# A change to a kernel

A Trainium2 kernel in raw Bass. Each change is traced through the code before it is run; then its result is given, and at the end why.

## The inputs

From the reference program:

~~~python
kernel_name = 'mk_conv_preact_d1_conv_nchw256_efd0a5'
_drawn_inputs = setup_inputs
def setup_inputs(seed: int = 0):
    np.random.seed(seed)
    _w = jnp.asarray
    def _rec_inputs():
        import jax
        import jax.numpy as jnp
        _gk = jax.random.key(seed)
        x = -0.0003957 + 1 * jax.random.normal(jax.random.fold_in(_gk, 1), (16, 256, 56, 56), jnp.float32)
        return x
    x = _rec_inputs()
    def _L0_conv_setup():
        import jax, jax.numpy as jnp
        import numpy as np
        OFFSETS8 = ((0, 1), (0, -1), (1, 0), (-1, 0), (1, 1), (1, -1), (-1, 1), (-1, -1))
        DIRS = 8
        key = jax.random.key(seed)
        k1, k2, k3, k4 = jax.random.split(key, 4)
        B, C, H, W = (16, 256, 56, 56)
        x = jax.random.normal(k1, (B, C, H, W), dtype=jnp.float32)
        dw_weight = jax.random.normal(k2, (C, 1, 3, 3), dtype=jnp.float32) * 0.1
        pw_weight = jax.random.normal(k3, (DIRS * C, C), dtype=jnp.float32) * 0.05
        pw_bias = jax.random.normal(k4, (DIRS * C,), dtype=jnp.float32) * 0.01
        return {'x': x, 'dw_weight': dw_weight, 'pw_weight': pw_weight, 'pw_bias': pw_bias}
    _L0_conv_all = _L0_conv_setup()
    _L0_conv_in = {k: v for k, v in _L0_conv_all.items() if k in ('dw_weight', 'pw_weight', 'pw_bias', )}
    del _L0_conv_all
    return {
        "x": x,
        "L0_conv_dw_weight": _L0_conv_in["dw_weight"],
        "L0_conv_pw_weight": _L0_conv_in["pw_weight"],
        "L0_conv_pw_bias": _L0_conv_in["pw_bias"],
    }
def setup_inputs(seed=0):
    import zlib
    import numpy as np
    out = dict(_drawn_inputs(seed))
    spreads = {}
    factors = {}
    for name, (base, spread) in spreads.items():
        noise = np.random.default_rng([zlib.crc32(name.encode()), seed]).standard_normal(out[name].shape)
        drawn = base * np.exp(spread * noise) if base else spread * noise
        out[name] = jnp.asarray(drawn.astype(out[name].dtype))
    for name, factor in factors.items():
        out[name] = (out[name] * factor).astype(out[name].dtype)
    return out
~~~

## The kernel

This version passes the check below. Parts that the changes do not touch are left out, as marked.

~~~python
import concourse.bass as bass
from concourse import mybir
from contextlib import ExitStack
import itertools
def preact_directional_conv(nc, x, pw_t, pw_b, dw, out):
    F32, F32R = mybir.dt.float32, mybir.dt.float32r
    ALU, ACT, AX = mybir.AluOpType, mybir.ActivationFunctionType, mybir.AxisListType
    P = 128
    B, C, H, W = x.shape
    HALVES = C // P
    DIRS = 8
    ROWS = 8
    TILES = H // ROWS
    PX = ROWS * W
    HP, WP = H + 2, W + 2
    TR = ROWS + 2
    PLANE = HP * WP
    GROUP = 8
    EPS = 1e-5
    STEPS = 2 * TILES
    BODIES = B // 2
    BANK = 512
    SLICES = 2
    SROWS = H // SLICES
    UP, DOWN, NEG = 0, 4, slice(1, 4)
    PAIRS = ((1, 5), (2, 6), (3, 7), (0, 4))
    GX_ROW = (1, 0, 2)
    NP = len(PAIRS)
    UNITS = HALVES * NP
    TAPS = 9
    CENTER = TAPS // 2
    TAPS_DVE = tuple(t for t in range(TAPS) if t != CENTER)
    NT = len(TAPS_DVE)
    CSTEPS = TILES
    SINGLE = CSTEPS - 1
    XROWS = 2 * TR
    H_SLOT = (0, 1, 2, 3, 0, 1, 2, 3, 1, 0, 2, 1, 3, 2)
    H_SLOTS = 4
    FIELD_AT = (0, 1, 2, 3, 1, 2, 3)
    FIELD_FRESH = (0, 4)
    GXR, GXW = 4 * ROWS + 2, W + 1
    GYR, GYW = 4 * ROWS + 1, W
    assert len(FIELD_AT) == TILES and len(H_SLOT) == STEPS
    UNITS_BODY = STEPS * UNITS
    MAP_GROUPS = 3
    CONV_BANK = 2 * MAP_GROUPS
    GROUPS = [q % MAP_GROUPS for q in range(UNITS_BODY - 4)] + [0, 1, 0, 2]
# ... lines 48 to 54 left out
    out_dst = out.rearrange("b (g p) h w -> b p g (h w)", p=P)
    x_all, out_all = x.rearrange("b c h w -> b c (h w)"), out.rearrange("b c h w -> b c (h w)")
    ctx = ExitStack()
    with ctx:
        def sb(name, shape, dt=F32):
            return ctx.enter_context(nc.sbuf_tensor(name, shape, dt))
        def sem(name):
            return ctx.enter_context(nc.semaphore(name))
        def window(base, dims):
            return bass.AP(base.tensor, base.offset, [list(base.ap[0])] + [list(d) for d in dims])
        xpad_t = [sb(f"xpad{i}", [P, HALVES * PLANE]) for i in range(2)]
        xpad = [t[:].rearrange("p (g r c) -> p g r c", g=HALVES, c=WP) for t in xpad_t]
        xn = [sb(f"xn{i}", [P, XROWS, WP]) for i in range(2)]
        hid = sb("hid", [P, 2, PX])
        hhi = sb("hhi", [P, H_SLOTS, 2, PX], F32R)
        hlo = sb("hlo", [P, H_SLOTS, 2, PX], F32R)
        acc = [sb(f"acc{i}", [P, HALVES, 2, 2, PX]) for i in range(2)]
        products = sb("products", [P, 5, 2, PX])
        GX_ALL = HALVES * GXR * GXW
        fields = sb("fields", [P, GX_ALL + HALVES * GYR * GYW])
        gx = fields[:, 0:GX_ALL].rearrange("p (g r c) -> p g r c", g=HALVES, c=GXW)
        gy = fields[:, GX_ALL:].rearrange("p (g r c) -> p g r c", g=HALVES, c=GYW)
        first = fields[:, 0:HALVES * H * W]
        first = first.rearrange("p (g c r w) -> p g c r w", g=HALVES, c=SLICES, w=W)
        w_raw = xpad_t[1][:, 0:HALVES * DIRS * C].rearrange("p (k m) -> p k m", k=HALVES)
        w_hi = sb("w_hi", [P, HALVES, DIRS * C], F32R)
        w_lo = sb("w_lo", [P, HALVES, DIRS * C], F32R)
        dw_f = sb("dw_f", [P, HALVES, 9])
        pb_f = sb("pb_f", [P, HALVES, DIRS])
        zeros = sb("zeros", [P, 2, WP])
        neg_half = sb("neg_half", [P, HALVES])
        spare = [sb(f"spare{i}", [P, 1]) for i in range(2)]
        squares_out = sb("squares_out", [P, SROWS, W], mybir.dt.bfloat16)
        part_sums = sb("part_sums", [P, HALVES, SLICES])
        part_neg = sb("part_neg", [P, HALVES, SLICES])
# ... lines 90 to 103 left out
        psum = ctx.enter_context(nc.psum_tensor("psum", [P, 8, BANK], F32))
        def rows_of(par, g, c):
            return xpad[par][:, g, 1 + c * SROWS:1 + (c + 1) * SROWS, 1:W + 1]
        def conv_of(n, c):
            b = 2 if isinstance(n, int) and c == 1 else CONV_BANK
            return psum[:, b:b + 2, 0:PX]
        def maps(q):
            b = 2 * GROUPS[q % UNITS_BODY]
            return psum[:, b:b + 2, 0:PX]
# ... lines 113 to 115 left out
        def step_of(c):
            ip, s = (c // CSTEPS) % 2, c % CSTEPS
            return ip, s, s % 2, 2 * (s // 2)
        def pair_of(nl):
            t = nl % TILES
            return (nl // TILES) * TPAIRS + t // 2, 2 * (t // 2), 1 if t == TILES - 1 else 2
        def left_of(j):
            return sum(1 for i in range(j % 2, j + 1, 2) if i % TPAIRS != TPAIRS - 1)
        def sums_of(nl):
            return acc[pair_of(nl)[0] % 2][:, :, :, nl % TILES % 2, :]
        def h_part(h, t, nl, kk):
            base = nl - t
            if t == TILES - 1:
                return h[:, H_SLOT[base + SINGLE], kk, :]
            return h[:, H_SLOT[base + 2 * (t // 2) + kk], t % 2, :]
        weights_in = sem("weights_in")
        small_in = sem("small_in")
        first_in = [[sem(f"first_in{g}{c}") for c in range(SLICES)] for g in range(HALVES)]
        x_in = [[sem(f"x_in{i}{g}") for g in range(HALVES)] for i in range(2)]
        laid = [sem(f"laid{i}") for i in range(2)]
        left_sent = [sem(f"left_sent{i}") for i in range(2)]
        all_sent = [sem(f"all_sent{i}") for i in range(2)]
        consts = sem("consts")
        pb_sum = sem("pb_sum")
        w_sum = sem("w_sum")
# ... lines 141 to 143 left out
        measure = sem("measure")
# ... lines 145 to 147 left out
        field_s = sem("field_s")
# ... lines 149 to 156 left out
        scaled_s = sem("scaled_s")
        prod_s = sem("prod_s")
        added_s = sem("added_s")
        sends = sem("sends")
        fold_s = sem("fold_s")
        ADDS = NP - 1
        PROD0, ADD0, SENT0 = UNITS, ADDS, 16
        TPAIRS = (TILES + 1) // 2
        HALF_STEPS = 2 * SLICES + 2
        MEASURES = HALVES * HALF_STEPS
        STAT = 10
        SCALES = 3
        CONSTS = 5
        PB_SUMS = 5
        FIRST = SLICES + 2 + 2 * (SLICES - 1)
        XN_OF = tuple(2 * HALVES - 1 if s == SINGLE else 2 if s < 2 else 1 for s in range(CSTEPS))
        START_OF = tuple(HALVES if s == SINGLE else 1 for s in range(CSTEPS))
        TAPS_OF = tuple(HALVES * NT if s == SINGLE else NT for s in range(CSTEPS))
        def upto(table, b0, c):
            return b0 * sum(table) + ((c // CSTEPS) * sum(table) + sum(table[:c % CSTEPS]))
        GELU_AT, START_AT, HHI_AT, NORM_AT = 0, 1, 2, 7
        WRAP_AT = (4, 3)
        MEASURE_AT = ((0, 3), (0, 5), (0, 6), (1, 3), (1, 4), (1, 5), (1, 6), (2, 3), (2, 4), (2, 5), (2, 6), (2, 7))
        STATS_TILE = 3
        assert len(MEASURE_AT) == MEASURES
        block = ctx.enter_context(nc.Block())
        def loop(engine, body):
            with engine.Fori(0, BODIES - 1) as i:
                body(i * STEPS, i * 2, False)
            body((BODIES - 1) * STEPS, (BODIES - 1) * 2, True)
        @block.sync
        def _(sp):
            def load_image(b, par):
                for g in range(HALVES):
                    sp.dma_start(xpad[par][:, g, 1:H + 1, 1:W + 1], x_src[b, g]).then_inc(x_in[par][g], 16)
            for g in range(HALVES):
                for c in range(SLICES):
                    sp.dma_start(first[:, g, c], x_src[0, g, :, c * SROWS:(c + 1) * SROWS, :]).then_inc(
                        first_in[g][c], 16)
            sp.dma_start(dw_f[:], dw.rearrange("(g p) t -> p g t", p=P)).then_inc(small_in, 16)
            sp.dma_start(pb_f[:], pw_b).then_inc(small_in, 16)
            sp.dma_start(w_raw, pw_t.rearrange("(k p) m -> p k m", p=P)).then_inc(weights_in, 16)
            sp.wait_ge(w_lo_s, 1)
            load_image(1, 1)
            def body(n0, b0, last):
                for nl in range(STEPS):
                    t, par = nl % TILES, (nl // TILES) % 2
                    if t == 0:
                        sp.wait_ge(field_s, n0 * 2 + (2 * nl + 4))
                        sp.dma_start(out_all[b0 + par], x_all[b0 + par]).then_inc(laid[par], 16)
                    if t == TILES - 2 and not last:
                        sp.wait_ge(field_s, n0 * 2 + (2 * nl + 4))
                        load_image(b0 + par + 2, par)
            loop(sp, body)
            for i in range(2):
                sp.wait_ge(all_sent[i], 16 * BODIES * TPAIRS + SENT0)
        @block.gpsimd
        def _(pool):
            nc.gpsimd.memset(neg_half[:], -0.5).then_inc(consts, 1)
            nc.gpsimd.memset(zeros[:], 0.0).then_inc(consts, 1)
            nc.gpsimd.memset(moments[:], 0.0).then_inc(consts, 1)
            for i in range(2):
                nc.gpsimd.memset(xn[i][:], 0.0).then_inc(consts, 1)
            pool.sem_inc(added_s, ADD0)
            pool.wait_ge(consts, CONSTS)
            for i in range(2):
                pool.dma_start(spare[i][:], zeros[:, 0, 0:1]).then_inc(all_sent[i], SENT0)
            for c in range(SLICES):
                pool.wait_ge(first_in[0][c], 16)
                nc.gpsimd.tensor_copy(rows_of(0, 0, c), first[:, 0, c]).then_inc(x_in[0][0], 16 // SLICES)
            def norm_scales(j, par):
                pool.wait_ge(stat, j * STAT + STAT)
                nc.gpsimd.tensor_tensor(rstd[par][:], var_eps[:], neg_half[:], ALU.pow).then_inc(scales, 1)
                pool.wait_ge(scales, j * SCALES + 1)
                nc.gpsimd.tensor_tensor(shift[par][:], mean_b[:, 0:3:2], rstd[par][:], ALU.mult).then_inc(scales, 1)
                nc.gpsimd.tensor_tensor(bias[par][:], pb_f[:], window(rstd[par][:], [[1, HALVES], [0, DIRS]]),
                                        ALU.mult).then_inc(scales, 1)
            def split_h(n, c):
                pool.wait_ge(hhi_s, n + (c + 1))
                slot = H_SLOT[c % STEPS]
                nc.gpsimd.tensor_tensor(hlo[:, slot], hid[:], hhi[:, slot].bitcast(F32),
                                        ALU.subtract).then_inc(hlo_s, 1)
            def differences(b0, nl):
                t, ip = nl % TILES, (nl // TILES) % 2
                if t == 0:
                    pool.wait_ge(wraps, b0 * 4 + (nl // TILES) * 4 + 4)
                lo = 0 if t in FIELD_FRESH else 1
                v, r, f = xpad[ip], t * ROWS, FIELD_AT[t] * ROWS
                nc.gpsimd.tensor_tensor(gx[:, :, f + 2 * lo:f + TR, :], v[:, :, r + 2 * lo:r + TR, 1:WP],
                                        v[:, :, r + 2 * lo:r + TR, 0:WP - 1], ALU.subtract).then_inc(field_s, 1)
                nc.gpsimd.tensor_tensor(gy[:, :, f + lo:f + ROWS + 1, :], v[:, :, r + lo + 1:r + TR, 1:W + 1],
                                        v[:, :, r + lo:r + ROWS + 1, 1:W + 1], ALU.subtract).then_inc(field_s, 1)
            def add_pair(n0, nl, k):
                pool.wait_ge(prod_s, n0 * UNITS + (nl * UNITS + (k + 1) * HALVES + PROD0))
                if k > 1:
                    pool.wait_ge(added_s, n0 * ADDS + (nl * ADDS + k - 1 + ADD0))
                if k == 1:
                    a, p = sums_of(nl)[:, 1], products[:, 0]
                else:
                    a = sums_of(nl).rearrange("p g s x -> p (g s) x")
                    p = products[:, 2 * k - 3:2 * k - 1].rearrange("p g s x -> p (g s) x")
                nc.gpsimd.tensor_tensor(a, a, p, ALU.add).then_inc(added_s, 1)
            def send(b0, nl, sign, done):
                j, t, width = pair_of(nl)
                pool.sem_inc(sends, 1)
                a = acc[j % 2][:, :, sign, 0:width, :].rearrange("p g t x -> p g (t x)")
                pool.dma_start(out_dst[b0 + nl // TILES, :, :, t * PX:(t + width) * PX], a,
                               accum_op=ALU.add).then_inc(done, 16)
            def send_left(n0, b0, nl):
                j, t, width = pair_of(nl)
                if t == 0:
                    pool.wait_ge(laid[nl // TILES], b0 * 8 + 16)
                pool.wait_ge(added_s, n0 * ADDS + ((nl + 1) * ADDS + ADD0))
                send(b0, nl, 0, left_sent[j % 2])
            def send_right(b0, nl):
                j = pair_of(nl)[0]
                pool.wait_ge(left_sent[j % 2], b0 * (8 * left_of(2 * TPAIRS - 2 + j % 2)) + 16 * left_of(j))
                send(b0, nl, 1, all_sent[j % 2])
            def send_single(n0, b0, nl):
                pool.wait_ge(added_s, n0 * ADDS + ((nl + 1) * ADDS + ADD0))
                a = sums_of(nl)
                nc.gpsimd.tensor_tensor(a[:, :, 1], a[:, :, 1], a[:, :, 0], ALU.add).then_inc(fold_s, 1)
                pool.wait_ge(fold_s, b0 + (nl // TILES + 1))
                send(b0, nl, 1, all_sent[pair_of(nl)[0] % 2])
            pool.wait_ge(pb_sum, PB_SUMS)
            norm_scales(0, 0)
            pool.wait_ge(w_hi_s, 1)
            nc.gpsimd.tensor_tensor(w_lo[:], w_raw, w_hi[:].bitcast(F32), ALU.subtract).then_inc(w_lo_s, 1)
            pool.wait_ge(first_s, FIRST)
            pool.wait_ge(x_in[0][1], 16)
            pool.wait_ge(measure, MEASURES)
            differences(0, 0)
            split_h(0, 0)
            split_h(0, 1)
            def body(n0, b0, last):
                for nl in range(STEPS):
                    t, par = nl % TILES, nl // TILES
                    more = lambda k: not (last and nl + k >= STEPS)
                    if more(1):
                        differences(b0, nl + 1)
                    if more(2):
                        split_h(n0, nl + 2)
                    add_pair(n0, nl, 1)
                    if t == STATS_TILE and not (last and par):
                        norm_scales(b0 + par + 1, 1 - par)
                    if t and t % 2 == 0:
                        send_right(b0, nl - 1)
                    add_pair(n0, nl, 2)
                    add_pair(n0, nl, 3)
                    if t == TILES - 1:
                        send_single(n0, b0, nl)
                    elif t % 2:
                        send_left(n0, b0, nl)
            loop(pool, body)
        @block.scalar
        def _(act):
            def wrap(b, par):
                for g in range(HALVES):
                    act.wait_ge(x_in[par][g], (b - par) * 8 + 16)
                v = xpad[par]
                nc.scalar.copy(v[:, :, 1:H + 1, 0:1], v[:, :, 1:H + 1, W:W + 1]).then_inc(wraps, 1)
                nc.scalar.copy(v[:, :, 1:H + 1, W + 1:WP], v[:, :, 1:H + 1, 1:2]).then_inc(wraps, 1)
                act.wait_ge(wraps, b * 4 + 2)
                nc.scalar.copy(v[:, :, 0:1, :], v[:, :, H:H + 1, :]).then_inc(wraps, 1)
                nc.scalar.copy(v[:, :, H + 1:HP, :], v[:, :, 1:2, :]).then_inc(wraps, 1)
# ... lines 322 to 327 left out
            def slice_squares(rows, g, c):
                nc.scalar.activation(squares_out[:], rows, ACT.Square, bias=moments[:, 2 * g:2 * g + 1],
                                     accum_out=part_sq[:, g, c:c + 1]).then_inc(measure, 1)
            def variance(g):
                nc.scalar.activation(part_var[:, g, :], part_sq[:, g, :], ACT.Copy, scale=1.0 / (H * W),
                                     accum_out=moments[:, 2 * g + 1:2 * g + 2]).then_inc(measure, 1)
# ... lines 334 to 349 left out
            def measure_first():
# ... lines 351 to 361 left out
                        slice_squares(first[:, 0, i - SLICES - 1], 0, i - SLICES - 1)
                    else:
                        variance(0)
                for c in range(SLICES):
                    act.wait_ge(first_in[1][c], 16)
                    nc.scalar.copy(rows_of(0, 1, c), first[:, 1, c]).then_inc(x_in[0][1], 16 // SLICES)
                act.wait_ge(first_s, SLICES + 2)
                act.wait_ge(measure, HALF_STEPS)
                slice_squares(first[:, 1, SLICES - 1], 1, SLICES - 1)
                act.wait_ge(first_s, FIRST)
                act.wait_ge(measure, HALF_STEPS + 1)
                variance(1)
                act.sem_inc(measure, MEASURES - HALF_STEPS - 2)
# ... lines 375 to 438 left out
            def body(n0, b0, last):
                for nl in range(STEPS):
                    t, par = nl % TILES, nl // TILES
                    more = lambda k: not (last and nl + k >= STEPS)
                    for u in range(UNITS):
                        add_bias(n0, nl, u)
                        if (t, u) in MEASURE_AT and not (last and par):
                            measure_step(b0 + par + 1, 1 - par, MEASURE_AT.index((t, u)))
                        if u == GELU_AT and more(2):
                            gelu(n0, b0, nl + 2)
                        if u == START_AT and more(3):
                            start_conv(n0, b0, nl + 3)
                        if u == HHI_AT and more(2):
                            split_h_hi(n0, nl + 2)
                        if u == NORM_AT and more(4):
                            normalise(b0, nl + 4)
                        if (t, u) == WRAP_AT and not (last and par):
                            wrap(b0 + par + 1, 1 - par)
            loop(act, body)
        @block.vector
        def _(dve):
            def group_stats(b):
                done = [0]
                def then(ins):
                    ins.then_inc(stat, 1)
                    done[0] += 1
                def wait():
                    dve.wait_ge(stat, b * STAT + done[0])
                by8 = lambda v: v.rearrange("p (a e) -> p a e", e=GROUP)
                wide = lambda v: window(v, [[1, 32 // GROUP], [0, GROUP]])
                dve.wait_ge(measure, b * MEASURES + MEASURES)
                then(nc.vector.transpose(mom_t[:], moments[:]))
                yield
                wait()
                then(nc.vector.reduce_sum(sums[:], by8(mom_t[:]), axis=AX.X))
                yield
                wait()
                then(nc.vector.tensor_scalar(by8(mean_t[:]), wide(sums[:]), 1.0 / GROUP, None, ALU.mult))
                yield
                wait()
                then(nc.vector.tensor_tensor(dev_t[:], mom_t[:], mean_t[:], ALU.subtract))
                yield
                wait()
                then(nc.vector.tensor_tensor(dev_t[:], dev_t[:], dev_t[:], ALU.mult))
                yield
                wait()
                then(nc.vector.reduce_sum(sums[:], by8(dev_t[:]), axis=AX.X))
                yield
                wait()
                then(nc.vector.tensor_scalar(by8(devs_t[:]), wide(sums[:]), 1.0 / GROUP, None, ALU.mult))
                yield
                wait()
                then(nc.vector.transpose(mean_b[:], mean_t[:]))
                yield
                then(nc.vector.transpose(devs_b[:], devs_t[:]))
                yield
                wait()
                then(nc.vector.scalar_tensor_tensor(var_eps[:], mean_b[:, 1:4:2], EPS, devs_b[:, 0:3:2],
                                                    ALU.add, ALU.add))
                yield
            def product(n0, nl, u, to):
                t, q = nl % TILES, nl * UNITS + u
                k, g = divmod(u, HALVES)
                r = FIELD_AT[t] * ROWS
                if u == 0:
                    dve.wait_ge(field_s, n0 * 2 + (2 * nl + 2))
                if k < len(GX_ROW):
                    at = (g * GXR + r + GX_ROW[k]) * GXW
                    field = window(fields[:, at:at + 1], [[1, 2], [GXW, ROWS], [1, W]])
                else:
                    at = GX_ALL + (g * GYR + r) * GYW
                    field = window(fields[:, at:at + 1], [[GYW, 2], [GYW, ROWS], [1, W]])
                dve.wait_ge(biased_s, n0 * (2 * UNITS) + (2 * q + 2))
                return nc.vector.tensor_tensor(to.rearrange("p s (r c) -> p s r c", c=W),
                                               maps(q).rearrange("p s (r c) -> p s r c", c=W), field, ALU.mult)
            def first_product(n0, b0, nl, g):
                j, t, width = pair_of(nl)
                if g == 0 and nl % TILES == t:
                    dve.wait_ge(all_sent[j % 2], b0 * (8 * TPAIRS) + (16 * (j // 2) + SENT0))
                product(n0, nl, g, sums_of(nl)[:, g]).then_inc(prod_s, 1)
            def second_product(n0, nl):
                product(n0, nl, HALVES, maps(nl * UNITS + HALVES)).then_inc(scaled_s, 1)
            def second_add(n0, nl):
                u = HALVES
                dve.wait_ge(prod_s, n0 * UNITS + (nl * UNITS + 1 + PROD0))
                dve.wait_ge(scaled_s, n0 + (nl + 1))
                a = sums_of(nl)[:, 0]
                nc.vector.tensor_tensor(a, maps(nl * UNITS + u), a, ALU.add).then_inc(prod_s, 1)
            def kept_product(n0, nl, u):
                k, g = divmod(u, HALVES)
                if g == 0 or k == 1:
                    dve.wait_ge(added_s, n0 * ADDS + (nl * ADDS + k - ADDS + ADD0))
                product(n0, nl, u, products[:, 2 * k - 3 + g if k > 1 else 0]).then_inc(prod_s, 1)
            def tap(n0, b0, c, j):
                ip, s, g, t = step_of(c)
                conv = conv_of(n0, c)
                ky, kx = divmod(TAPS_DVE[j], 3)
                if s == SINGLE:
                    for g in range(HALVES):
                        if j == 0:
                            dve.wait_ge(start_s, upto(START_OF, b0, c) + (g + 1))
                        else:
                            dve.wait_ge(tap_s, upto(TAPS_OF, b0, c) + (2 * (j - 1) + g + 1))
                        d = conv[:, g, :].rearrange("p (r c) -> p r c", c=W)
                        nc.vector.scalar_tensor_tensor(
                            d, xn[c % 2][:, g * TR + ky:g * TR + ky + ROWS, kx:kx + W],
                            dw_f[:, g, TAPS_DVE[j]:TAPS_DVE[j] + 1], d, ALU.mult, ALU.add).then_inc(tap_s, 1)
                    return
                if j == 0:
                    dve.wait_ge(start_s, upto(START_OF, b0, c + 1))
                else:
                    dve.wait_ge(tap_s, upto(TAPS_OF, b0, c) + j)
                d = conv.rearrange("p a (r c) -> p a r c", c=W)
                nc.vector.scalar_tensor_tensor(
                    d, xn[c % 2][:, ky:ky + 2 * ROWS, kx:kx + W].rearrange("p (a r) c -> p a r c", a=2),
                    dw_f[:, g, TAPS_DVE[j]:TAPS_DVE[j] + 1], d, ALU.mult, ALU.add).then_inc(tap_s, 1)
            def measure_first():
                dve.wait_ge(consts, CONSTS)
                centered = acc[0][:].rearrange("p g s t x -> p (g s t x)")[:, 0:SROWS * W]
                for c in range(SLICES):
                    dve.wait_ge(first_in[1][c], 16)
                    nc.vector.reduce_sum(part_sums[:, 1, c:c + 1], first[:, 1, c].rearrange("p r w -> p (r w)"),
                                         axis=AX.X).then_inc(first_s, 1)
                dve.wait_ge(first_s, SLICES)
                nc.vector.reduce_sum(sums[:, 0:1], part_sums[:, 1, :], axis=AX.X).then_inc(first_s, 1)
                dve.wait_ge(first_s, SLICES + 1)
                nc.vector.tensor_scalar(moments[:, 2:3], sums[:, 0:1], -1.0 / (H * W), None,
                                        ALU.mult).then_inc(first_s, 1)
                for c in range(SLICES - 1):
                    dve.wait_ge(first_s, SLICES + 2 + 2 * c)
                    nc.vector.tensor_scalar(centered, first[:, 1, c].rearrange("p r w -> p (r w)"),
                                            moments[:, 2:3], None, ALU.add).then_inc(first_s, 1)
                    dve.wait_ge(first_s, SLICES + 3 + 2 * c)
                    nc.vector.scalar_tensor_tensor(centered, centered, 1.0, centered, ALU.mult, ALU.mult,
                                                   accum_out=part_sq[:, 1, c:c + 1]).then_inc(first_s, 1)
# ... lines 574 to 591 left out
            join(w_raw, C, w_sum)
            dve.wait_ge(w_sum, PB_SUMS)
            nc.vector.tensor_copy(w_hi[:], w_raw).then_inc(w_hi_s, 1)
            dve.sem_inc(prod_s, PROD0)
            for c in range(3):
                for j in range(NT):
                    tap(0, 0, c, j)
            def body(n0, b0, last):
                for nl in range(STEPS):
                    t, par = nl % TILES, nl // TILES
                    taps = iter(range(NT) if not (last and nl + 3 >= STEPS) else ())
                    def tap_next():
                        for j in itertools.islice(taps, 1):
                            tap(n0, b0, nl + 3, j)
                    stats = iter(group_stats(b0 + par + 1) if t == STATS_TILE and not (last and par) else ())
                    def stats_next():
                        for _step in itertools.islice(stats, 1):
                            pass
                    first_product(n0, b0, nl, 0)
                    stats_next()
                    first_product(n0, b0, nl, 1)
                    stats_next()
                    tap_next()
                    stats_next()
                    second_product(n0, nl)
                    stats_next()
                    tap_next()
                    stats_next()
                    second_add(n0, nl)
                    stats_next()
                    kept_product(n0, nl, 3)
                    stats_next()
                    tap_next()
                    stats_next()
                    kept_product(n0, nl, 4)
                    stats_next()
                    tap_next()
                    stats_next()
                    kept_product(n0, nl, 5)
                    tap_next()
                    kept_product(n0, nl, 6)
                    tap_next()
                    tap_next()
                    kept_product(n0, nl, 7)
                    tap_next()
            loop(dve, body)
        @block.tensor
        def _(pe):
            def make_maps(n0, nl, u):
                t, q = nl % TILES, nl * UNITS + u
                need = nl + (1 if t == TILES - 1 else 2)
                wanted = t % 2 == 0
                pe.wait_ge(prod_s, n0 * UNITS + (last_user(q) + 1 + PROD0))
                if u == 0 and wanted:
                    pe.wait_ge(hhi_s, n0 + need)
                for side in range(2):
                    d, g = unit_map(u, side)
                    col = d * C + g * P
                    steps = [(w, hhi, kk) for kk in range(HALVES) for w in (w_hi, w_lo)]
                    steps += [(w_hi, hlo, kk) for kk in range(HALVES)]
                    for s, (w, h, kk) in enumerate(steps):
                        if u == 0 and side == 0 and s == 2 * HALVES and wanted:
                            pe.wait_ge(hlo_s, n0 + need)
                        last = nc.tensor.matmul(maps(q)[:, side, :], w[:, kk, col:col + P], h_part(h, t, nl, kk),
                                                start=s == 0, stop=s == len(steps) - 1)
                    last.then_inc(maps_s, 1)
            pe.wait_ge(w_lo_s, 1)
            def body(n0, b0, last):
                for nl in range(STEPS):
                    for u in range(UNITS):
                        make_maps(n0, nl, u)
            loop(pe, body)
def kernel(x, L0_conv_dw_weight, L0_conv_pw_weight, L0_conv_pw_bias):
    import numpy as np
    import concourse.bacc as bacc
# ... lines 667 to 679 left out
    args = {k: nc.dram_tensor(k, a.shape, mybir.dt.from_np(a.dtype), kind="ExternalInput").ap()
            for k, a in arrays.items()}
    out = nc.dram_tensor("out", x.shape, mybir.dt.float32, kind="ExternalOutput").ap()
# ... lines 683 to 686 left out
~~~

## The check

Each version is built for the chip and then run in the instruction-level simulator with its race detector on. The run must end, and the outputs must be finite and agree with the reference within bounds. A version can fail by a data race, a semaphore race, a deadlock, NaN or inf, wrong values, a read of memory that it has not written, or a refusal by the build. The simulator fills memory that was never written with NaN and refuses most reads of bytes that still belong to an earlier tile. The race detector takes semaphore waits and drains, with what follows from them, as order. Queue order serves between TensorE's matmuls and transposes, except in the row-tile case below; on another engine it does not order a compute instruction's write after an earlier compute instruction's read, whatever the distance. It also counts as data races, when nothing orders them, two engines on one PSUM bank and 32-partition quadrant, reads included; two matmuls from different row tiles of one tiling mode into one bank and quadrant; and two Pool instructions in which different Q7 cores both read or both write the same 16 partitions, the cores being counted from each operand's start partition. A wait on an engine's compute instruction covers its earlier compute instructions. Most reads of SBUF or PSUM bytes last written under another tensor's name are refused, padding included.

## Change 1, to the kernel above

~~~diff
--- before.py
+++ after.py
@@ -36,11 +36,11 @@
     XROWS = 2 * TR
     H_SLOT = (0, 1, 2, 3, 0, 1, 2, 3, 1, 0, 2, 1, 3, 2)
     H_SLOTS = 4
-    FIELD_AT = (0, 1, 2, 3, 1, 2, 3)
-    FIELD_FRESH = (0, 4)
-    GXR, GXW = 4 * ROWS + 2, W + 1
-    GYR, GYW = 4 * ROWS + 1, W
-    assert len(FIELD_AT) == TILES and len(H_SLOT) == STEPS
+    FIELD_AT = (0, 1, 2, 0, 1, 2, 0, 2, 0, 1, 2, 0, 1, 2)
+    FIELD_FRESH = (0, 3, 6, 7, 8, 11)
+    GXR, GXW = 3 * ROWS + 2, W + 1
+    GYR, GYW = 3 * ROWS + 1, W
+    assert len(FIELD_AT) == STEPS == len(H_SLOT)
     UNITS_BODY = STEPS * UNITS
     MAP_GROUPS = 3
     CONV_BANK = 2 * MAP_GROUPS
@@ -68,13 +68,17 @@
         hid = sb("hid", [P, 2, PX])
         hhi = sb("hhi", [P, H_SLOTS, 2, PX], F32R)
         hlo = sb("hlo", [P, H_SLOTS, 2, PX], F32R)
-        acc = [sb(f"acc{i}", [P, HALVES, 2, 2, PX]) for i in range(2)]
+        PAIR_SUMS = HALVES * 2 * 2 * PX
+        sums_t = sb("acc", [P, 2 * PAIR_SUMS + PAIR_SUMS // 2])
+        acc = [sums_t[:, i * PAIR_SUMS:(i + 1) * PAIR_SUMS].rearrange("p (g s t x) -> p g s t x", g=HALVES, s=2, t=2)
+               for i in range(2)]
+        acc.append(sums_t[:, 2 * PAIR_SUMS:].rearrange("p (g s t x) -> p g s t x", g=HALVES, s=2, t=1))
         products = sb("products", [P, 5, 2, PX])
         GX_ALL = HALVES * GXR * GXW
         fields = sb("fields", [P, GX_ALL + HALVES * GYR * GYW])
         gx = fields[:, 0:GX_ALL].rearrange("p (g r c) -> p g r c", g=HALVES, c=GXW)
         gy = fields[:, GX_ALL:].rearrange("p (g r c) -> p g r c", g=HALVES, c=GYW)
-        first = fields[:, 0:HALVES * H * W]
+        first = sums_t[:, 0:HALVES * H * W]
         first = first.rearrange("p (g c r w) -> p g c r w", g=HALVES, c=SLICES, w=W)
         w_raw = xpad_t[1][:, 0:HALVES * DIRS * C].rearrange("p (k m) -> p k m", k=HALVES)
         w_hi = sb("w_hi", [P, HALVES, DIRS * C], F32R)
@@ -83,7 +87,6 @@
         pb_f = sb("pb_f", [P, HALVES, DIRS])
         zeros = sb("zeros", [P, 2, WP])
         neg_half = sb("neg_half", [P, HALVES])
-        spare = [sb(f"spare{i}", [P, 1]) for i in range(2)]
         squares_out = sb("squares_out", [P, SROWS, W], mybir.dt.bfloat16)
         part_sums = sb("part_sums", [P, HALVES, SLICES])
         part_neg = sb("part_neg", [P, HALVES, SLICES])
@@ -116,13 +119,14 @@
         def step_of(c):
             ip, s = (c // CSTEPS) % 2, c % CSTEPS
             return ip, s, s % 2, 2 * (s // 2)
-        def pair_of(nl):
-            t = nl % TILES
-            return (nl // TILES) * TPAIRS + t // 2, 2 * (t // 2), 1 if t == TILES - 1 else 2
-        def left_of(j):
-            return sum(1 for i in range(j % 2, j + 1, 2) if i % TPAIRS != TPAIRS - 1)
-        def sums_of(nl):
-            return acc[pair_of(nl)[0] % 2][:, :, :, nl % TILES % 2, :]
+        def place_of(n):
+            b, t = divmod(n, TILES)
+            if t == TILES - 1:
+                return b, 2, b, t, 1
+            k = b * TPAIRS + t // 2
+            return b, k % 2, k // 2, t - t % 2, 2
+        def sums_of(n):
+            return acc[place_of(n)[1]][:, :, :, n % TILES - place_of(n)[3], :]
         def h_part(h, t, nl, kk):
             base = nl - t
             if t == TILES - 1:
@@ -134,7 +138,7 @@
         x_in = [[sem(f"x_in{i}{g}") for g in range(HALVES)] for i in range(2)]
         laid = [sem(f"laid{i}") for i in range(2)]
         left_sent = [sem(f"left_sent{i}") for i in range(2)]
-        all_sent = [sem(f"all_sent{i}") for i in range(2)]
+        all_sent = [sem(f"all_sent{i}") for i in range(3)]
         consts = sem("consts")
         pb_sum = sem("pb_sum")
         w_sum = sem("w_sum")
@@ -159,9 +163,12 @@
         added_s = sem("added_s")
         sends = sem("sends")
         fold_s = sem("fold_s")
+        last_x = sem("last_x")
+        final_s = sem("final_s")
+        last_sent = [sem(f"last_sent{g}") for g in range(HALVES)]
         ADDS = NP - 1
-        PROD0, ADD0, SENT0 = UNITS, ADDS, 16
-        TPAIRS = (TILES + 1) // 2
+        PROD0, ADD0 = UNITS, ADDS
+        TPAIRS = TILES // 2
         HALF_STEPS = 2 * SLICES + 2
         MEASURES = HALVES * HALF_STEPS
         STAT = 10
@@ -176,14 +183,13 @@
             return b0 * sum(table) + ((c // CSTEPS) * sum(table) + sum(table[:c % CSTEPS]))
         GELU_AT, START_AT, HHI_AT, NORM_AT = 0, 1, 2, 7
         WRAP_AT = (4, 3)
-        MEASURE_AT = ((0, 3), (0, 5), (0, 6), (1, 3), (1, 4), (1, 5), (1, 6), (2, 3), (2, 4), (2, 5), (2, 6), (2, 7))
-        STATS_TILE = 3
+        MEASURE_AT = ((0, 3), (0, 4), (0, 5), (0, 6), (1, 3), (1, 4), (1, 5), (1, 6), (2, 2), (2, 3), (2, 4), (2, 5))
+        STATS_TILE, SCALES_TILE = 2, 3
         assert len(MEASURE_AT) == MEASURES
         block = ctx.enter_context(nc.Block())
-        def loop(engine, body):
-            with engine.Fori(0, BODIES - 1) as i:
-                body(i * STEPS, i * 2, False)
-            body((BODIES - 1) * STEPS, (BODIES - 1) * 2, True)
+        def run(body):
+            for i in range(BODIES):
+                body(i * STEPS, i * 2, i == BODIES - 1)
         @block.sync
         def _(sp):
             def load_image(b, par):
@@ -207,9 +213,17 @@
                     if t == TILES - 2 and not last:
                         sp.wait_ge(field_s, n0 * 2 + (2 * nl + 4))
                         load_image(b0 + par + 2, par)
-            loop(sp, body)
+            run(body)
+            sp.wait_ge(laid[1], 16 * BODIES)
+            for g in range(HALVES):
+                sp.wait_ge(final_s, g + 1)
+                sp.dma_start(out_dst[B - 1, :, g, (TILES - 1) * PX:TILES * PX],
+                             products[:, g, 0, :]).then_inc(last_sent[g], 16)
+            for g in range(HALVES):
+                sp.wait_ge(last_sent[g], 16)
             for i in range(2):
-                sp.wait_ge(all_sent[i], 16 * BODIES * TPAIRS + SENT0)
+                sp.wait_ge(all_sent[i], 16 * (B * TPAIRS // 2))
+            sp.wait_ge(all_sent[2], 16 * (B - 1))
         @block.gpsimd
         def _(pool):
             nc.gpsimd.memset(neg_half[:], -0.5).then_inc(consts, 1)
@@ -219,11 +233,10 @@
                 nc.gpsimd.memset(xn[i][:], 0.0).then_inc(consts, 1)
             pool.sem_inc(added_s, ADD0)
             pool.wait_ge(consts, CONSTS)
-            for i in range(2):
-                pool.dma_start(spare[i][:], zeros[:, 0, 0:1]).then_inc(all_sent[i], SENT0)
-            for c in range(SLICES):
-                pool.wait_ge(first_in[0][c], 16)
-                nc.gpsimd.tensor_copy(rows_of(0, 0, c), first[:, 0, c]).then_inc(x_in[0][0], 16 // SLICES)
+            for g in range(HALVES):
+                for c in range(SLICES):
+                    pool.wait_ge(first_in[g][c], 16)
+                    nc.gpsimd.tensor_copy(rows_of(0, g, c), first[:, g, c]).then_inc(x_in[0][g], 16 // SLICES)
             def norm_scales(j, par):
                 pool.wait_ge(stat, j * STAT + STAT)
                 nc.gpsimd.tensor_tensor(rstd[par][:], var_eps[:], neg_half[:], ALU.pow).then_inc(scales, 1)
@@ -236,78 +249,89 @@
                 slot = H_SLOT[c % STEPS]
                 nc.gpsimd.tensor_tensor(hlo[:, slot], hid[:], hhi[:, slot].bitcast(F32),
                                         ALU.subtract).then_inc(hlo_s, 1)
-            def differences(b0, nl):
+            def differences(b0, nl, axis):
                 t, ip = nl % TILES, (nl // TILES) % 2
-                if t == 0:
+                if t == 0 and axis == 0:
                     pool.wait_ge(wraps, b0 * 4 + (nl // TILES) * 4 + 4)
-                lo = 0 if t in FIELD_FRESH else 1
-                v, r, f = xpad[ip], t * ROWS, FIELD_AT[t] * ROWS
-                nc.gpsimd.tensor_tensor(gx[:, :, f + 2 * lo:f + TR, :], v[:, :, r + 2 * lo:r + TR, 1:WP],
-                                        v[:, :, r + 2 * lo:r + TR, 0:WP - 1], ALU.subtract).then_inc(field_s, 1)
-                nc.gpsimd.tensor_tensor(gy[:, :, f + lo:f + ROWS + 1, :], v[:, :, r + lo + 1:r + TR, 1:W + 1],
-                                        v[:, :, r + lo:r + ROWS + 1, 1:W + 1], ALU.subtract).then_inc(field_s, 1)
+                lo = 0 if nl % STEPS in FIELD_FRESH else 1
+                v, r, f = xpad[ip], t * ROWS, FIELD_AT[nl % STEPS] * ROWS
+                if axis == 0:
+                    nc.gpsimd.tensor_tensor(gx[:, :, f + 2 * lo:f + TR, :], v[:, :, r + 2 * lo:r + TR, 1:WP],
+                                            v[:, :, r + 2 * lo:r + TR, 0:WP - 1],
+                                            ALU.subtract).then_inc(field_s, 1)
+                else:
+                    nc.gpsimd.tensor_tensor(gy[:, :, f + lo:f + ROWS + 1, :], v[:, :, r + lo + 1:r + TR, 1:W + 1],
+                                            v[:, :, r + lo:r + ROWS + 1, 1:W + 1],
+                                            ALU.subtract).then_inc(field_s, 1)
             def add_pair(n0, nl, k):
                 pool.wait_ge(prod_s, n0 * UNITS + (nl * UNITS + (k + 1) * HALVES + PROD0))
                 if k > 1:
                     pool.wait_ge(added_s, n0 * ADDS + (nl * ADDS + k - 1 + ADD0))
                 if k == 1:
-                    a, p = sums_of(nl)[:, 1], products[:, 0]
+                    a, p = sums_of(n0 + nl)[:, 1], products[:, 0]
                 else:
-                    a = sums_of(nl).rearrange("p g s x -> p (g s) x")
+                    a = sums_of(n0 + nl).rearrange("p g s x -> p (g s) x")
                     p = products[:, 2 * k - 3:2 * k - 1].rearrange("p g s x -> p (g s) x")
                 nc.gpsimd.tensor_tensor(a, a, p, ALU.add).then_inc(added_s, 1)
-            def send(b0, nl, sign, done):
-                j, t, width = pair_of(nl)
+            def send(n, sign, done):
+                b, buf, used, t, width = place_of(n)
                 pool.sem_inc(sends, 1)
-                a = acc[j % 2][:, :, sign, 0:width, :].rearrange("p g t x -> p g (t x)")
-                pool.dma_start(out_dst[b0 + nl // TILES, :, :, t * PX:(t + width) * PX], a,
-                               accum_op=ALU.add).then_inc(done, 16)
-            def send_left(n0, b0, nl):
-                j, t, width = pair_of(nl)
-                if t == 0:
-                    pool.wait_ge(laid[nl // TILES], b0 * 8 + 16)
-                pool.wait_ge(added_s, n0 * ADDS + ((nl + 1) * ADDS + ADD0))
-                send(b0, nl, 0, left_sent[j % 2])
-            def send_right(b0, nl):
-                j = pair_of(nl)[0]
-                pool.wait_ge(left_sent[j % 2], b0 * (8 * left_of(2 * TPAIRS - 2 + j % 2)) + 16 * left_of(j))
-                send(b0, nl, 1, all_sent[j % 2])
-            def send_single(n0, b0, nl):
-                pool.wait_ge(added_s, n0 * ADDS + ((nl + 1) * ADDS + ADD0))
-                a = sums_of(nl)
+                pool.dma_start(out_dst[b, :, :, t * PX:(t + width) * PX],
+                               acc[buf][:, :, sign].rearrange("p g t x -> p g (t x)"),
+                               accum_op=ALU.add).then_inc(done[buf], 16)
+            def send_left(n):
+                if n % TILES == 1:
+                    pool.wait_ge(laid[n // TILES % 2], 16 * (n // TILES // 2 + 1))
+                pool.wait_ge(added_s, (n + 1) * ADDS + ADD0)
+                send(n, 0, left_sent)
+            def send_right(n):
+                b, buf, used, t, width = place_of(n)
+                pool.wait_ge(left_sent[buf], 16 * (used + 1))
+                send(n, 1, all_sent)
+            def fold(n):
+                pool.wait_ge(added_s, (n + 1) * ADDS + ADD0)
+                a = sums_of(n)
                 nc.gpsimd.tensor_tensor(a[:, :, 1], a[:, :, 1], a[:, :, 0], ALU.add).then_inc(fold_s, 1)
-                pool.wait_ge(fold_s, b0 + (nl // TILES + 1))
-                send(b0, nl, 1, all_sent[pair_of(nl)[0] % 2])
+            def send_folded(n):
+                pool.wait_ge(fold_s, n // TILES + 1)
+                send(n, 1, all_sent)
             pool.wait_ge(pb_sum, PB_SUMS)
             norm_scales(0, 0)
             pool.wait_ge(w_hi_s, 1)
             nc.gpsimd.tensor_tensor(w_lo[:], w_raw, w_hi[:].bitcast(F32), ALU.subtract).then_inc(w_lo_s, 1)
             pool.wait_ge(first_s, FIRST)
-            pool.wait_ge(x_in[0][1], 16)
-            pool.wait_ge(measure, MEASURES)
-            differences(0, 0)
+            for axis in range(2):
+                differences(0, 0, axis)
             split_h(0, 0)
             split_h(0, 1)
             def body(n0, b0, last):
                 for nl in range(STEPS):
                     t, par = nl % TILES, nl // TILES
                     more = lambda k: not (last and nl + k >= STEPS)
+                    n = n0 + nl
                     if more(1):
-                        differences(b0, nl + 1)
+                        differences(b0, nl + 1, 0)
+                    if t == 0 and n:
+                        send_folded(n - 1)
+                    elif t and t % 2 == 0:
+                        send_left(n - 1)
+                    if more(1):
+                        differences(b0, nl + 1, 1)
                     if more(2):
                         split_h(n0, nl + 2)
-                    add_pair(n0, nl, 1)
-                    if t == STATS_TILE and not (last and par):
+                    if more(1):
+                        add_pair(n0, nl, 1)
+                    if t == SCALES_TILE and not (last and par):
                         norm_scales(b0 + par + 1, 1 - par)
+                    if more(1):
+                        add_pair(n0, nl, 2)
                     if t and t % 2 == 0:
-                        send_right(b0, nl - 1)
-                    add_pair(n0, nl, 2)
-                    add_pair(n0, nl, 3)
-                    if t == TILES - 1:
-                        send_single(n0, b0, nl)
-                    elif t % 2:
-                        send_left(n0, b0, nl)
-            loop(pool, body)
+                        send_right(n - 1)
+                    if more(1):
+                        add_pair(n0, nl, 3)
+                        if t == TILES - 1:
+                            fold(n)
+            run(body)
         @block.scalar
         def _(act):
             def wrap(b, par):
@@ -362,9 +386,6 @@
                         slice_squares(first[:, 0, i - SLICES - 1], 0, i - SLICES - 1)
                     else:
                         variance(0)
-                for c in range(SLICES):
-                    act.wait_ge(first_in[1][c], 16)
-                    nc.scalar.copy(rows_of(0, 1, c), first[:, 1, c]).then_inc(x_in[0][1], 16 // SLICES)
                 act.wait_ge(first_s, SLICES + 2)
                 act.wait_ge(measure, HALF_STEPS)
                 slice_squares(first[:, 1, SLICES - 1], 1, SLICES - 1)
@@ -454,7 +475,7 @@
                             normalise(b0, nl + 4)
                         if (t, u) == WRAP_AT and not (last and par):
                             wrap(b0 + par + 1, 1 - par)
-            loop(act, body)
+            run(body)
         @block.vector
         def _(dve):
             def group_stats(b):
@@ -499,7 +520,7 @@
             def product(n0, nl, u, to):
                 t, q = nl % TILES, nl * UNITS + u
                 k, g = divmod(u, HALVES)
-                r = FIELD_AT[t] * ROWS
+                r = FIELD_AT[nl] * ROWS
                 if u == 0:
                     dve.wait_ge(field_s, n0 * 2 + (2 * nl + 2))
                 if k < len(GX_ROW):
@@ -511,24 +532,45 @@
                 dve.wait_ge(biased_s, n0 * (2 * UNITS) + (2 * q + 2))
                 return nc.vector.tensor_tensor(to.rearrange("p s (r c) -> p s r c", c=W),
                                                maps(q).rearrange("p s (r c) -> p s r c", c=W), field, ALU.mult)
-            def first_product(n0, b0, nl, g):
-                j, t, width = pair_of(nl)
-                if g == 0 and nl % TILES == t:
-                    dve.wait_ge(all_sent[j % 2], b0 * (8 * TPAIRS) + (16 * (j // 2) + SENT0))
-                product(n0, nl, g, sums_of(nl)[:, g]).then_inc(prod_s, 1)
+            def first_product(n0, nl, g):
+                b, buf, used, t, width = place_of(n0 + nl)
+                if g == 0 and nl % TILES == t and used:
+                    dve.wait_ge(all_sent[buf], 16 * used)
+                product(n0, nl, g, sums_of(n0 + nl)[:, g]).then_inc(prod_s, 1)
             def second_product(n0, nl):
                 product(n0, nl, HALVES, maps(nl * UNITS + HALVES)).then_inc(scaled_s, 1)
             def second_add(n0, nl):
                 u = HALVES
                 dve.wait_ge(prod_s, n0 * UNITS + (nl * UNITS + 1 + PROD0))
                 dve.wait_ge(scaled_s, n0 + (nl + 1))
-                a = sums_of(nl)[:, 0]
+                a = sums_of(n0 + nl)[:, 0]
                 nc.vector.tensor_tensor(a, maps(nl * UNITS + u), a, ALU.add).then_inc(prod_s, 1)
             def kept_product(n0, nl, u):
                 k, g = divmod(u, HALVES)
                 if g == 0 or k == 1:
                     dve.wait_ge(added_s, n0 * ADDS + (nl * ADDS + k - ADDS + ADD0))
                 product(n0, nl, u, products[:, 2 * k - 3 + g if k > 1 else 0]).then_inc(prod_s, 1)
+            def last_tile(n0, nl):
+                n, par = n0 + nl, (nl // TILES) % 2
+                a, r = sums_of(n), 1 + (TILES - 1) * ROWS
+                first_product(n0, nl, 0)
+                first_product(n0, nl, 1)
+                for u in range(HALVES, UNITS):
+                    g = u % HALVES
+                    product(n0, nl, u, maps(nl * UNITS + u)).then_inc(scaled_s, 1)
+                    if u == HALVES:
+                        dve.wait_ge(prod_s, n * UNITS + HALVES + PROD0)
+                        right = a[:, :, 1].rearrange("p g (r c) -> p g r c", c=W)
+                        nc.vector.tensor_tensor(right, right, xpad[par][:, :, r:r + ROWS, 1:W + 1],
+                                                ALU.add).then_inc(last_x, 1)
+                        dve.wait_ge(last_x, 1)
+                    dve.wait_ge(prod_s, n * UNITS + (u - HALVES) + 1 + PROD0)
+                    dve.wait_ge(scaled_s, n + (u - HALVES) + 1)
+                    nc.vector.tensor_tensor(a[:, g], maps(nl * UNITS + u), a[:, g], ALU.add).then_inc(prod_s, 1)
+                    if u >= UNITS - HALVES:
+                        dve.wait_ge(prod_s, n * UNITS + u + 1 + PROD0)
+                        nc.vector.tensor_tensor(products[:, g, 0, :], a[:, g, 0], a[:, g, 1],
+                                                ALU.add).then_inc(final_s, 1)
             def tap(n0, b0, c, j):
                 ip, s, g, t = step_of(c)
                 conv = conv_of(n0, c)
@@ -554,7 +596,7 @@
                     dw_f[:, g, TAPS_DVE[j]:TAPS_DVE[j] + 1], d, ALU.mult, ALU.add).then_inc(tap_s, 1)
             def measure_first():
                 dve.wait_ge(consts, CONSTS)
-                centered = acc[0][:].rearrange("p g s t x -> p (g s t x)")[:, 0:SROWS * W]
+                centered = fields[:, 0:SROWS * W]
                 for c in range(SLICES):
                     dve.wait_ge(first_in[1][c], 16)
                     nc.vector.reduce_sum(part_sums[:, 1, c:c + 1], first[:, 1, c].rearrange("p r w -> p (r w)"),
@@ -596,27 +638,28 @@
             for c in range(3):
                 for j in range(NT):
                     tap(0, 0, c, j)
+            stats = iter(())
+            def stats_next():
+                for _step in itertools.islice(stats, 1):
+                    pass
             def body(n0, b0, last):
+                nonlocal stats
                 for nl in range(STEPS):
                     t, par = nl % TILES, nl // TILES
                     taps = iter(range(NT) if not (last and nl + 3 >= STEPS) else ())
                     def tap_next():
                         for j in itertools.islice(taps, 1):
                             tap(n0, b0, nl + 3, j)
-                    stats = iter(group_stats(b0 + par + 1) if t == STATS_TILE and not (last and par) else ())
-                    def stats_next():
-                        for _step in itertools.islice(stats, 1):
-                            pass
-                    first_product(n0, b0, nl, 0)
-                    stats_next()
-                    first_product(n0, b0, nl, 1)
+                    if last and nl == STEPS - 1:
+                        last_tile(n0, nl)
+                        return
+                    first_product(n0, nl, 0)
+                    stats_next()
+                    first_product(n0, nl, 1)
                     stats_next()
                     tap_next()
-                    stats_next()
                     second_product(n0, nl)
-                    stats_next()
                     tap_next()
-                    stats_next()
                     second_add(n0, nl)
                     stats_next()
                     kept_product(n0, nl, 3)
@@ -624,17 +667,22 @@
                     tap_next()
                     stats_next()
                     kept_product(n0, nl, 4)
-                    stats_next()
                     tap_next()
-                    stats_next()
                     kept_product(n0, nl, 5)
                     tap_next()
                     kept_product(n0, nl, 6)
+                    if t == STATS_TILE and not (last and par):
+                        stats = iter(group_stats(b0 + par + 1))
+                    stats_next()
                     tap_next()
+                    stats_next()
                     tap_next()
+                    stats_next()
                     kept_product(n0, nl, 7)
                     tap_next()
-            loop(dve, body)
+                    stats_next()
+                    stats_next()
+            run(body)
         @block.tensor
         def _(pe):
             def make_maps(n0, nl, u):
@@ -660,7 +708,7 @@
                 for nl in range(STEPS):
                     for u in range(UNITS):
                         make_maps(n0, nl, u)
-            loop(pe, body)
+            run(body)
 def kernel(x, L0_conv_dw_weight, L0_conv_pw_weight, L0_conv_pw_bias):
     import numpy as np
     import concourse.bacc as bacc
~~~

### Trace

1. Hunks in order.
- `FIELD_AT` (14 entries) and `FIELD_FRESH` become per step; the field ring shrinks to 26 and 25 rows.
- `acc` becomes three views of one tensor `sums_t`; `first` moves from `fields` to `sums_t`; `spare` goes.
- `place_of` replaces `pair_of`/`left_of`; `all_sent` has three semaphores; `last_x`, `final_s`, `last_sent` are new; `SENT0` goes; `TPAIRS` = 3.
- `MEASURE_AT` moves earlier; `STATS_TILE` 2, `SCALES_TILE` 3; `Fori` is unrolled.
- SP stores the last tile from `products`; new final waits.
- Pool copies both halves of image 0; `differences` splits by axis; sends reordered; the waits on `x_in[0][1]` and `measure` go.
- ScalarE loses its copies of half 1.
- VectorE: `first_product`, `last_tile`, `centered` in `fields`, statistics spread over tiles 2 and 3.

2. Space, bytes per partition. `acc`: 2×3584×4 = 28672 before, 8960×4 = 35840 now (+7168). `fields`: before 2×34×57 + 2×33×56 = 7572 words, now 2964 + 2800 = 5764 (−7232 bytes). Net change is −64 bytes, less `spare`. `first` needs 6272 ≤ 8960 words; `centered` needs 1568 ≤ 5764. All within bounds.

3. Does Pool overwrite `centered`? `differences(0, 0, axis)` writes `fields` after `pool.wait_ge(first_s, FIRST)`; FIRST = 6, and VectorE's increments count 2+1+1+2 = 6, the last being the final `centered` access. The removed `measure` wait guarded `first` inside `fields`, which no longer lies there. `centered` is written by `tensor_scalar` before it is read.

4. Does `first_product` overwrite `first` too soon? Readers: ScalarE's `measure_first`, Pool's copies, VectorE's. `product` waits `field_s >= 2`, covering Pool's earlier copies, and `biased_s >= 2`, from ScalarE's `add_bias` (left out), called in the body after the prologue. VectorE's own reads finish before `first_s` = 6, which Pool awaited before `field_s`. `first` and `acc` share the name `acc`, so no foreign-name read arises. `differences(0,0,0)` waits `wraps >= 4`, and `wrap` waits both `x_in` at 16, replacing the other removed wait.

5. Field ring, write after read. `differences(nl+1)` follows `add_pair(nl-1, 3)`, which waited `prod_s` for all 8 units of step nl−1. Only step nl's reads can overlap. Step nl reads gx rows r..r+9 and gy rows r..r+8.
- 0→1 (r=0, f=8, lo=1): writes gx 10–17, gy 9–16, clear of 0–9 and 0–8.
- 1→2: gx 18–25, gy 17–24; reads reach 17 and 16; within 26 and 25.
- 2→3 (fresh, f=0): gx 0–9 against 16–25. 5→6, 7→8, 10→11 are the same shape.
- 6→7 (fresh, f=16): gx 16–25 against 0–9.
- 13→0: r=16, f=0 fresh.
Non-fresh steps 1, 2, 4, 5, 9, 10, 12, 13 each follow slot f−8 of the preceding tile of the same image (step 8 is t=1, fresh; step 9 is t=2), so borrowed rows hold the right data. `field_s` still counts two per step.

6. Sends and buffer reuse. Pairs k = 0,1,2 | 3,4,5 use buf 0,1,0 | 1,0,1 with `used` 0,0,1 | 1,2,2; the single tile uses buf 2 with `used` = b. `send_left(n-1)` runs at t = 2,4,6, then `send_right(n-1)` in the same step after `left_sent >= 16*(used+1)`. `first_product` at n=4 waits `all_sent[0] >= 16`, sent at step 2. At n=7 it waits `all_sent[1] >= 16`, sent at step 4; n=9 waits `all_sent[0] >= 32`, sent at step 6. At n=13 it waits `all_sent[2] >= 16`, from `send_folded(6)` at step 7. No cycle appears. Finals: 48 pairs give 24 per buffer = `B*TPAIRS//2`; singles n = 6..104 give 15 = B−1.

7. Can two DMAs be in flight on one semaphore? A later send from a buffer follows `added_s`, which follows a `first_product` that waited for the previous `all_sent` total of that buffer, itself after the previous `left_sent`. Each wait therefore names a complete total. `laid[par]` for image b+2 is issued after `field_s >= 2nl+4` at its t=0, produced by Pool after it waited the earlier `laid` in `send_left`. `send_left(n)` waits `laid` at t=1: n=15 gives `laid[0] >= 32`. Later sends of that image are issued after that wait. `fold` precedes `send_folded` through `fold_s >= n//7+1`.

8. Statistics. ScalarE's twelfth measure now sits at (2,5); VectorE waits on `measure` after `kept_product(6)` at t=2, whose `biased_s` wait already passed unit 6. Five steps run at t=2 and five at t=3 (after both first products, `second_add`, `kept_product(3)`, one tap): 10 = STAT. Pool's `norm_scales` at t=3 follows `add_pair(1)`; VectorE's last statistics step needs `added_s` and `field_s` from the previous step only. The next image's measuring rewrites `moments` after `add_bias` of later tiles; that chain runs through left-out lines (`add_bias`, `measure_step`, `normalise`). `var_eps` is rewritten at least three steps after Pool's `pow`, ordered through `added_s`.

9. `last_tile`, n=111, base of `prod_s` = 888+8 = 896. The first products give 897, 898. At u=2: `product` raises `scaled_s` to 112; wait `prod_s >= 898`; add of x into `a[:, :, 1]`; `last_x`. Unit u waits `prod_s >= 896+u-1`, the write by unit u−2 of the same g, and `scaled_s >= 111+u-1`, its own product. After unit u the count is 896+u+1, matching TensorE's `last_user(q)+1` form. GROUPS for q=104..111 are 2,0,1,2,0,1,0,2; each reuse follows an earlier unit's product or add, provided `last_user` (left out) reports it. Each add has one PSUM input. xpad rows 49–56 of image 15 are raw x, never reloaded.

10. Does the final write to `products[:, g, 0, :]` race Pool's read? Pool reads `products[:, 0]` in `add_pair(110, 1)` and `products[:, 1:3]` in `add_pair(110, 2)`. `last_tile` has no `added_s` wait. For slot 0: `kept_product(110, 6)` waits `added_s >= 330+3-3+3 = 333`, which covers only step 109. `last_tile`'s `field_s >= 224` comes from `differences(111, 1)`, issued before `add_pair(110, 1)`. `all_sent[2] >= 240` comes from step 105. So the direct waits do not cover step 110's adds. The remaining route is `biased_s` through TensorE: `hlo_s` for step 111 came from `split_h` at step 109, also too early; `hhi_s` and `prod_s` carry only ScalarE and VectorE history. ScalarE's Pool dependencies outside `add_bias` (`scales`, split chain) end by step 109. `more(2)` is false at step 110. `send_left(110)` lies after, but its semaphore is awaited only by Pool. The write at u=6 into `products[:, 0, 0]` is thus unordered against `add_pair(110, 1)`, and u=7's write into slot 1 against `add_pair(110, 2)`. Only a wait inside the left-out `add_bias` could close it, and none of its visible counters ties to `added_s`.

11. SP's last store waits `laid[1] >= 128` and `final_s`; its columns are touched by no accumulate. `products[:, g, 0, :]` is contiguous per partition.

12. Steps 2–9 and 11 close, with no build refusal, deadlock or semaphore fault found. Step 10 leaves a write after read on `products` between VectorE and Pool with no ordering wait, independent of schedule for a detector that goes by waits. The forecast is a data race at the last tile.

Verdict before the run: it fails with a data race (chance of passing: 12 in 100).

### Result

The version failed with a data race.

~~~text
RaceCondition: Single-core race (core 0)
WRITE(products) without proper synchronization with prior op READ(products) which is Pool instruction #854, but this WRITE is only synchronized with Pool instructions through #853.
Prior Instruction I-1965 :  PL TensorTensor wait:S[prod_s]>=892 out=[dt.float32@acc_set+5824:[[8960, 128], [896, 2], [1, 448]]] in=[dt.float32@acc_set+5824:[[8960, 128], [896, 2], [1, 448]], dt.float32@products_set:[[4480, 128], [1, 896]]] op=AluOpType.add  update:S[added_s]++1
Current Instruction I-12224 : DVE TensorTensor wait:S[prod_s]>=903 out=[dt.float32@products_set:[[4480, 128], [1, 448]]] in=[dt.float32@acc_set+7168:[[8960, 128], [1, 448]], dt.float32@acc_set+7616:[[8960, 128], [1, 448]]] op=AluOpType.add  update:S[final_s]++1
~~~

## Trying a fix

Step 10 found this fault: Pool I-1965 (prod_s>=892) is add_pair(110, 1), reading slot 0, and DVE I-12224 (prod_s>=903) is the u=6 final add. The repair here supplies an added_s wait covering the reads of slots 0 and 1.

~~~diff
--- before.py
+++ after.py
@@ -569,4 +569,5 @@
                     nc.vector.tensor_tensor(a[:, g], maps(nl * UNITS + u), a[:, g], ALU.add).then_inc(prod_s, 1)
                     if u >= UNITS - HALVES:
+                        dve.wait_ge(added_s, n * ADDS + ADD0)
                         dve.wait_ge(prod_s, n * UNITS + u + 1 + PROD0)
                         nc.vector.tensor_tensor(products[:, g, 0, :], a[:, g, 0], a[:, g, 1],
~~~

With n = 111 the wait asks for 111*3+3 = 336, which added_s reaches only after all three adds of step 110, so both slots are read before either final add writes. Pool's last add needs prod_s >= 896, reached before last_tile, so no cycle arises and no later increment overshoots. Each wait names the final total. The store by SP or its closing waits could still hide another fault, but their counts agree with the code. Chance of passing: 90 in 100.

The patched version passed the check.

The run confirms that the race is gone and that no second fault appears in the simulator; the patched version was not run on a chip. The patch cures the fault with slightly more order than needed: 334 covers the write at u=6 and 335 that at u=7, so 336 gives up the overlap with `add_pair(110, 3)`. The wait repeated at u=7 adds nothing. No other printed place needs mending.

## Why change 1 failed

By the check's terms, a write needs a wait that covers another engine's earlier read. Before the change, `dve.wait_ge(added_s, ...)` in `kept_product` protected every reuse of `products`.

The Trainium skill's "Trainium Architecture — The Big Picture" says engines synchronize only through semaphores, so a chip is exposed too: the first or second Pool add of step 110, if still unfinished when the fold overwrites its slot, would add wrong data into tile 5 of image 15 (not run).

The trace in hindsight. Step 10 decided it, and its 333 and 224 hold. One phrase there is false: "`hhi_s` and `prod_s` carry only ScalarE and VectorE history"; `prod_s` also carries Pool history through `added_s` and `field_s`, still short of the read. Step 9's "Each add has one PSUM input" is false for the `xpad` add and the final fold, which have none. Steps 4, 8, 9 and 10 rested on left-out lines. The message settles that `add_bias` supplies no covering order; the patched version's pass settles the others for the simulator.

To carry over. When a special last-iteration path reuses a scratch buffer such as `products` for a new write, find the wait that guards the ordinary writers (`added_s` in `kept_product`) and check by count that the order on the new path covers the other engine's last read of the bytes it overwrites.
